# A change to a kernel

A Trainium2 kernel in raw Bass. Each change is traced through the code before it is run; then its result is given, and at the end why.

## The inputs

From the reference program:

~~~python
kernel_name = 'mk_xattn_ffn_d1_seqx_r2_d04c1f'
~~~

The reference program's inputs, by name, type and shape:

~~~text
x: float32 [8, 512, 512]
ctx_1024: float32 [8, 77, 512]
mask_BxSxS2_bk1: bool [8, 512, 77]
L0_xattn_W_merge: float32 [512, 512]
L0_xattn_b_merge: float32 [512]
L0_ffn_sim_matrix: float32 [512, 16]
L0_ffn_gates: float32 [16]
L0_ffn_q_proj: float32 [16, 512, 64]
L0_ffn_k_proj: float32 [16, 512, 64]
L0_ffn_v_proj: float32 [16, 512, 64]
L0_ffn_o_proj: float32 [16, 64, 512]
~~~

## The kernel

This version passes the check below. Parts that the changes do not touch are left out, as marked.

~~~python
from contextlib import ExitStack
import concourse.bass as bass
from concourse import mybir
ALU = mybir.AluOpType
ACT = mybir.ActivationFunctionType
AX = mybir.AxisListType
F32 = mybir.dt.float32
F32R = mybir.dt.float32r
U8 = mybir.dt.uint8
P = 128
NEG_INF = -1.0e9
CAUSAL_FILL = -1.0e30
# ... lines 13 to 25 stand in the diff
    def __init__(self):
        self.base, self.k, self.static = 0, 0, 0
    def step(self):
        self.k += 1
        return self.base + self.k
    def now(self):
        return self.base + self.k
    def bank(self):
        return (self.static + self.k - 1) % 2
    def enter(self, turn, per):
        assert per % 2 == 0
        self.first = self.base + self.k
        self.base, self.static, self.k = self.first + per * turn, self.first, 0
    def leave(self, per, turns):
        assert self.k == per, (self.k, per)
        self.base = self.static = self.first + per * turns
        self.k = 0
def products(a, b):
    return ((a[0], b[0]), (a[0], b[1]), (a[1], b[0]))
def cross_attention_then_experts_kernel(nc, x, ctx_in, mask, merge_t, bias, sim, gates, w_qkv, w_o, out):
    B, S, D = x.shape
    C = ctx_in.shape[1]
    E = sim.shape[1]
    DH = w_qkv.shape[2] // E // 3
    TILES = S // P
    KC = D // P
    Q3 = 3 * DH
    PAIRS = E // 2
    SLOTS = TILES * PAIRS
    OC = E * DH // P
    HALF = OC // 2
# ... lines 57 to 62 left out
    x2_dram = nc.dram_tensor("x2_scratch", (B, S, D), F32, kind="Internal").ap()
    whole = ExitStack()
    with whole:
        def alloc(stack):
            def sb(name, shape, dt=F32):
                return stack.enter_context(nc.sbuf_tensor(name, shape, dt))
            def ps(name):
                return stack.enter_context(nc.psum_tensor(name, [P, 512], F32))
            def sem(name):
                return stack.enter_context(nc.semaphore(name))
            def pair(name, shape):
                return (sb(name + "_hi", shape, F32R), sb(name + "_lo", shape, F32R))
            return sb, ps, sem, pair
        sb, _, sem, pair = alloc(whole)
        Wqkv = pair("Wqkv", [P, W_COLS])
        simn = pair("simn", [P, KC, E])
        ident = sb("ident", [P, P])
# ... lines 80 to 86 left out
        with first:
            sb, ps, sem, pair = alloc(first)
# ... lines 89 to 98 left out
            fill = sb("fill", [P, TILES, C])
# ... lines 100 to 116 left out
            stats = sb("stats", [P, TILES, 6])
            mv = sb("mv", [P, TILES, 2])
# ... lines 119 to 168 left out
            exp_done = sem("exp_done")
# ... lines 170 to 193 left out
            def turns(i, p):
                return i // 2 + 1 if isinstance(i, int) else (i - p) // 2 + 1
            def from_batch(i, least):
                return not isinstance(i, int) or i >= least
            with nc.Block() as block:
# ... lines 199 to 264 left out
                    def step(i, p, score, ahead, back):
                        if back:
                            pool.wait_ge(att_hi, i)
                            pool.tensor_tensor(att[1][:], att_f[:], att[0][:].bitcast(F32), ALU.subtract
                                               ).then_inc(att_lo, 1)
                        if score:
                            pool.wait_ge(ld_mask[p], 16 * turns(i, p))
                            pool.wait_ge(ctx_hi, i + 1)
                            if from_batch(i, 1):
                                pool.wait_ge(max_ready, i)
                            pool.tensor_tensor(ctx[p][1][0:C, :], CTX[p][:], ctx[p][0][0:C, :].bitcast(F32),
                                               ALU.subtract).then_inc(ctx_lo, 1)
                            masks(i, p)
                        if ahead:
                            power(i + 1, 1 - p)
                        if score:
                            pool.wait_ge(w_hi, i + 1)
                            dst = bass.ds(i * W_PIECE, W_PIECE)
                            pool.tensor_tensor(Wqkv[1][:, dst], stage[:], Wqkv[0][:, dst].bitcast(F32),
                                               ALU.subtract).then_inc(w_lo, 1)
# ... lines 285 to 364 left out
                def _(dve):
                    own = Seq()
                    def link(ins):
                        ins.then_inc(dve_own, 1)
                        dve.wait_ge(dve_own, own.step())
                    def lo(dst, src, hi, signal):
                        dve.tensor_tensor(dst, src, hi.bitcast(F32), ALU.subtract).then_inc(signal, 1)
# ... lines 372 to 412 left out
                    def step(i, p, score, ahead, back):
                        q = 1 - p
                        j = i - 1
                        if back:
                            dve.wait_ge(exp_done, TILES * i)
                            dve.reciprocal(row_inv[:], row_sum[:]).then_inc(inv_ready, 1)
# ... lines 419 to 454 left out
                    dve.tensor_scalar(neg_sig[:], gate_e[:], -1.0, None, ALU.mult).then_inc(const_ready, 1)
                    dve.wait_ge(ld_sim, 16)
                    dve.tensor_tensor(sim_sq[:], sim_f[:], sim_f[:], ALU.mult).then_inc(dve_init, 1)
                    dve.wait_ge(sim_summed, 1)
                    dve.tensor_scalar(sim_ss[:], psST[:, 0:E], NORM_FLOOR ** 2, None, ALU.max).then_inc(sim_summed, 1)
# ... lines 460 to 466 left out
                def _(pe):
# ... lines 468 to 475 left out
                    def move_x(m, p, c):
                        if c == 0:
                            pe.wait_ge(ld_x[p], 16 * turns(m, p))
# ... lines 479 to 496 left out
                    def step(i, p, score, ahead, back):
# ... lines 498 to 550 left out
        experts_block(nc, whole, alloc, x2_dram, w_o, out, Wqkv, simn, ident, ident_r, causal_r, rev, neg_sig,
                      neg_half, const_ready, (B, S, D, E, DH, TILES, KC, Q3, PAIRS, SLOTS, OC, HALF))
def experts_block(nc, whole, alloc, x2_dram, w_o, out, Wqkv, simn, ident, ident_r, causal_r, rev, neg_sig,
                  neg_half, const_ready, sizes):
# ... lines 555 to 575 stand in the diff
    stats = sb("b_stats", [P, 6])
    mv = sb("b_mv", [P, 2])
    pow_in = sb("pow_in", [P, 2])
    pow_tmp = sb("pow_tmp", [P, 2])
# ... lines 580 to 586 stand in the diff
    pick1 = sb("pick1", [P, E])
# ... lines 588 to 596 stand in the diff
    psM = ps("psM")
# ... lines 598 to 604 stand in the diff
    h_ready = sem("h_ready")
    moved = sem("moved")
    moved_hi = sem("moved_hi")
    moved_lo = sem("moved_lo")
    logits_moved, logitT_zero = sem("logits_moved"), sem("logitT_zero")
    qkv_summed = sem("qkv_summed")
    expert_added = sem("expert_added")
    nat_ready = sem("nat_ready")
# ... lines 613 to 627 stand in the diff
        body(1, True, True, True)
        with eng.Fori(0, LOOP) as n:
            for s, per in seqs:
                s.enter(n, per)
            body(n + 2, True, True, True)
            for s, per in seqs:
                s.leave(per, LOOP)
        body(B - 1, True, True, False)
        body(B, False, True, False)
    def job_lists(k, b, qkv, attn, last_prep):
        j, g = divmod(k, PAIRS)
        prepare = qkv and (last_prep or j < TILES - 1)
        return j, g, prepare
    def tile_copies(k, qkv, attn):
# ... lines 642 to 659 stand in the diff
            def store_y(b, i):
                sp.wait_ge(y_ready, TILES * (b - 1) + i + 1)
                sp.dma_start(row(out, b - 1, i), resid[i % 2][:]).then_inc(y_out[i % 2], 16)
            def load_resid(b, i):
                if not isinstance(b, int) or TILES * (b - 1) + i >= 2:
                    sp.wait_ge(y_out[i % 2], 16 * (2 * (b - 1) + i // 2))
# ... lines 666 to 674 stand in the diff
                    if attn and j == 2:
                        store_y(b, 0)
                        load_resid(b, 2)
# ... lines 678 to 686 left out
        def _(pool):
            def powers(t, p):
                pool.wait_ge(pow_asked, t + 1)
                pool.tensor_tensor(pow_out[p][:], pow_in[:], neg_half[:, 0:2], ALU.pow).then_inc(pow_done, 1)
# ... lines 691 to 734 stand in the diff
                act.wait_ge(moved, moves.step())
                act.activation(hT[p][0][:], psT[moves.bank()][:], ACT.Copy).then_inc(moved_hi, 1)
            def gate(t):
                act.wait_ge(gate_in_ready, t + 1)
                act.activation(gate_exp[:], gate_in[:], ACT.Exp).then_inc(gate_exp_ready, 1)
            def copy_logits():
                act.wait_ge(moved, moves.step())
                act.activation(logitT[0:E, :], psT[moves.bank()][0:E, 0:P], ACT.Copy).then_inc(moved_hi, 1)
            copy_h(0, 0)
# ... lines 744 to 778 stand in the diff
                        n = moves.step()
# ... lines 780 to 817 stand in the diff
                link(dve.reciprocal(pow_tmp[:, 1:2], pow_tmp[:, 0:1]))
                link(dve.scalar_tensor_tensor(out=pow_tmp[:, 1:2], in0=mv[:, 1:2], scalar=float(D),
                                              in1=pow_tmp[:, 1:2], op0=ALU.mult, op1=ALU.mult))
# ... lines 821 to 835 stand in the diff
                link(dve.tensor_reduce(g1[:, 0:1], logit[:], AX.X, ALU.max))
                link(dve.scalar_tensor_tensor(out=rank[:], in0=logit[:], scalar=g1[:, 0:1], in1=rev[:],
                                              op0=ALU.is_equal, op1=ALU.mult))
                link(dve.tensor_reduce(g1[:, 1:2], rank[:], AX.X, ALU.max))
                link(dve.tensor_scalar(pick1[:], rev[:], g1[:, 1:2], None, ALU.is_equal))
                link(dve.scalar_tensor_tensor(out=other[:], in0=pick1[:], scalar=CAUSAL_FILL, in1=logit[:],
                                              op0=ALU.mult, op1=ALU.add))
                link(dve.tensor_reduce(g1[:, 2:3], other[:], AX.X, ALU.max))
            def gates_2(t, p):
# ... lines 845 to 852 left out
                dve.tensor_scalar(gate_in[:], logit[:], 0.0, g1[:, 5:6], ALU.max, ALU.add).then_inc(gate_in_ready, 1)
                link(dve.scalar_tensor_tensor(out=chosen[:], in0=picks[:], scalar=g1[:, 4:5], in1=active[:],
                                              op0=ALU.mult, op1=ALU.add))
            def gates_3(t, p):
                dve.wait_ge(gate_exp_ready, t + 1)
                link(dve.tensor_tensor(chosen[:], chosen[:], gate_exp[:], ALU.mult))
                link(dve.tensor_reduce(g1[:, 6:7], chosen[:], AX.X, ALU.add))
                link(dve.reciprocal(g1[:, 7:8], g1[:, 6:7]))
# ... lines 861 to 867 stand in the diff
            gates_2(0, 0)
            gates_3(0, 0)
            def body(b, qkv, attn, prep):
                for k in range(SLOTS):
                    j, g, prepare = job_lists(k, b, qkv, attn, prep)
                    t = TILES * b + j
                    tp = j % 2
                    if qkv:
                        dve.wait_ge(qkv_summed, SLOTS * b + k + 1)
                        if g == 0:
                            dve.wait_ge(rw_ready, t + 1)
                        for e in range(2):
                            src = psQ[g % 4][:, e * Q3:(e + 1) * Q3]
                            w = RW[tp][:, 2 * g + e:2 * g + e + 1]
                            if g == 0:
                                dve.tensor_scalar(acc[e][:], src, w, None, ALU.mult).then_inc(expert_added, 1)
                            else:
                                dve.wait_ge(expert_added, 2 * (SLOTS * b + k) + e - 1)
                                dve.scalar_tensor_tensor(out=acc[e][:], in0=src, scalar=w, in1=acc[e][:],
                                                         op0=ALU.mult, op1=ALU.add).then_inc(expert_added, 1)
                    if qkv and g == PAIRS - 1:
# ... lines 889 to 962 stand in the diff
                for c in range(KC):
                    for n, (a, b) in enumerate(products(simn, hT[p])):
# ... lines 965 to 981 stand in the diff
                    tp = j % 2
                    if qkv:
                        n = SLOTS * b + k
                        if not isinstance(b, int) or n >= 4:
                            pe.wait_ge(expert_added, 2 * (n - 3))
                        for c in range(KC):
                            for m, (x, w) in enumerate(products(hT[tp], Wv)):
                                last = pe.matmul(psQ[g % 4][:, 0:PW], x[:, c * P:(c + 1) * P],
                                                 w[:, c, g * PW:(g + 1) * PW],
# ... lines 991 to 1011 stand in the diff
                            pe.wait_ge(moved_lo, qk3_moved)
                        cols = slice(0, (i + 1) * P)
                        for n, (q, kk) in enumerate(products(qkT, qkT)):
                            last = pe.matmul(psM[:, cols], q[:, 0, i * P:(i + 1) * P], kk[:, 1, cols],
                                             start=(n == 0), stop=(n == 2), skip_group_check=True)
                            if n == 0:
                                pe.matmul(psM[:, i * P:(i + 1) * P], ident_r[:], causal_r[:], start=False,
# ... lines 1019 to 1071 stand in the diff
    import numpy as _np
    import concourse.bacc as _bacc
    from concourse import mybir as _mybir
    from concourse.bass_utils import run_bass_kernel_spmd as _run
    E, D, DH = L0_ffn_q_proj.shape
# ... lines 1077 to 1079 left out
    qkv = _np.stack([_np.asarray(w) for w in (L0_ffn_q_proj, L0_ffn_k_proj, L0_ffn_v_proj)], 2)
# ... lines 1081 to 1093 left out
    for name, a in laid.items():
        a = _np.ascontiguousarray(a)
        arrays[f"in_{name}"] = a
        args.append(nc.dram_tensor(f"in_{name}", a.shape, _mybir.dt.from_np(a.dtype), kind="ExternalInput").ap())
    for i, (shape, dtype) in enumerate(_OUTS):
        dt = _mybir.dt.from_np(_np.dtype(dtype))
        args.append(nc.dram_tensor(f"out_{i}", shape, dt, kind="ExternalOutput").ap())
# ... lines 1101 to 1103 left out
~~~

## The check

Each version is built for the chip and then run in the instruction-level simulator with its race detector on. The run must end, and the outputs must be finite and agree with the reference within bounds. A version can fail by a data race, a semaphore race, a deadlock, NaN or inf, wrong values, a read of memory that it has not written, or a refusal by the build. The simulator fills memory that was never written with NaN and refuses most reads of bytes that still belong to an earlier tile.

## Change 1, to the kernel above

~~~diff
--- before.py
+++ after.py
@@ -13,13 +13,15 @@
 LN_EPS = 1e-5
 NORM_FLOOR = 1e-12
 HEAD_SCALE = 0.125
-SCORES_AT = {0: 0, 3: 1, 6: 2, 9: 3}
-PROBS_T_AT = {3: 0, 6: 1, 9: 2, 12: 3}
-VALUES_AT = {5: 0, 8: 1, 11: 2, 14: 3}
-MIX_AT = {6: 0, 9: 1, 19: 2, 23: 3}
-QK_T_AT = {1: 3, 14: 0, 21: 1, 30: 2}
-MIXED_T_AT = {14: (0, 0), 16: (0, 1), 19: (1, 0), 20: (1, 1), 23: (2, 0), 24: (2, 1), 27: (3, 0), 28: (3, 1)}
-PROJECT_AT = {16: (0, 0), 18: (0, 1), 21: (1, 0), 22: (1, 1), 25: (2, 0), 26: (2, 1), 29: (3, 0), 30: (3, 1)}
+SCORES_AT = {0: 0, 2: 1, 4: 2, 6: 3}
+PROBS_T_AT = {2: 0, 4: 1, 6: 2, 8: 3}
+GATES_AT = {1: 0, 3: 1, 5: 2, 7: 3}
+GATES_T_AT = {5: 0, 9: 1}
+VALUES_AT = {8: 0, 11: 1}
+QK_T_AT = {1: 3, 14: 0, 22: 1, 30: 2}
+MIX_AT = {10: (0, 0), 11: (0, 1), 12: (0, 2), 13: (0, 3),
+          18: (1, 0), 19: (1, 1), 20: (1, 2), 21: (1, 3)}
+PROJECT_AT = {13: (0, 0), 15: (0, 1), 17: (1, 0), 18: (1, 1), 21: (2, 0), 23: (2, 1), 25: (3, 0), 26: (3, 1)}
 STATS_SLOT, NORM_SLOT, H_T_SLOT, LOGITS_SLOT = 0, 1, 2, 4
 LOGITS_T_SLOT = 5
 class Seq:
@@ -555,21 +557,24 @@
     B, S, D, E, DH, TILES, KC, Q3, PAIRS, SLOTS, OC, HALF = sizes
     N_TILES = B * TILES
     PW = 2 * Q3
+    GK = 32 + E
     sb, ps, sem, pair = alloc(whole)
     Wo = pair("Wo", [P, OC, D])
-    wo_stage = [sb(f"wo_stage{p}", [P, D * 2]) for p in range(2)]
-    X2 = [sb(f"X2_{p}", [P, D]) for p in range(2)]
-    H = [sb(f"H{p}", [P, D]) for p in range(2)]
+    X2 = sb("X2", [P, D])
+    H = sb("H", [P, D])
     hT = [pair(f"hT{p}", [P, D]) for p in range(2)]
     acc = [sb(f"acc{k}", [P, Q3]) for k in range(2)]
     nat = [sb(f"nat{p}", [P, Q3]) for p in range(2)]
     qkT = pair("qkT", [DH, 2, S])
-    V = pair("V", [P, TILES, DH])
+    V = pair("V", [P, TILES, 2, DH])
     probs = [sb(f"probs{p}", [P, S]) for p in range(2)]
-    probsT = pair("probsT", [P, S])
-    attended = [sb(f"attended{p}", [P, DH]) for p in range(2)]
-    mixed = [sb(f"mixed{p}", [P, E, DH]) for p in range(2)]
-    mixedT = [pair(f"mixedT{p}", [P, HALF * P]) for p in range(2)]
+    probsT = [pair(f"probsT{h}", [P, (4 * h + 3) * P]) for h in range(2)]
+    attT = [sb(f"attT{h}", [P, 2 * P]) for h in range(2)]
+    gates_q = sb("gates_q", [P, (TILES + 1) * 64])
+    gatesT = sb("gatesT", [GK, S], F32R)
+    spread = sb("spread", [GK, OC, P], F32R)
+    mixed_f = [sb(f"mixed_f{p}", [P, 2, 2 * P]) for p in range(2)]
+    mixedT = pair("mixedT", [P, OC, 2 * P])
     resid = [sb(f"resid{p}", [P, D]) for p in range(2)]
     RW = [sb(f"RW{p}", [P, E]) for p in range(2)]
     RW_all = sb("RW_all", [P, N_TILES * E])
@@ -580,7 +585,7 @@
     pow_out = [sb(f"pow_out{p}", [P, 2]) for p in range(2)]
     neg_mx = [sb(f"neg_mx{p}", [P, 2]) for p in range(2)]
     p_sum = [sb(f"p_sum{p}", [P, 1]) for p in range(2)]
-    p_inv = sb("p_inv", [P, 1])
+    p_inv = [sb(f"p_inv{p}", [P, 1]) for p in range(2)]
     logitT = sb("logitT", [P, P])
     logit = sb("logit", [P, E])
     rank = sb("rank", [P, E])
@@ -588,9 +593,8 @@
     picks = sb("picks", [P, E])
     other = sb("other", [P, E])
     active = sb("active", [P, E])
-    chosen = sb("chosen", [P, E])
-    gate_in = sb("gate_in", [P, E])
-    gate_exp = sb("gate_exp", [P, E])
+    chosen = picks
+    gate_in, gate_exp = other, rank
     g1 = sb("g1", [P, 8])
     psQ = [ps(f"psQ{k}") for k in range(4)]
     psT = [ps(f"psT{k}") for k in range(2)]
@@ -598,7 +602,7 @@
     psO = ps("psO")
     ld_wo = [sem(f"ld_wo{p}") for p in range(2)]
     wo_hi, wo_lo = sem("wo_hi"), sem("wo_lo")
-    x2_in = [sem(f"x2_in{p}") for p in range(2)]
+    x2_in = sem("x2_in")
     res_in = [sem(f"res_in{p}") for p in range(2)]
     y_out = [sem(f"y_out{p}") for p in range(2)]
     pow_asked, pow_done = sem("pow_asked"), sem("pow_done")
@@ -613,15 +617,20 @@
     v_hi, v_lo = sem("v_hi"), sem("v_lo")
     scored = sem("scored")
     neg_max_ready = sem("neg_max_ready")
-    m_free = sem("m_free")
+    exp_done = sem("b_exp_done")
     valued = sem("valued")
-    mixed_ready = sem("mixed_ready")
+    inv_made = sem("inv_made")
+    gates_divided = sem("gates_divided")
+    attT_out = sem("attT_out")
+    mix_hi, mix_lo = sem("mix_hi"), sem("mix_lo")
+    spread_made = sem("spread_made")
     projected = sem("projected")
     y_ready = sem("y_ready")
     gate_in_ready, gate_exp_ready = sem("gate_in_ready"), sem("gate_exp_ready")
     rw_ready, rw_kept = sem("rw_ready"), sem("rw_kept")
     own2 = sem("own2")
-    MOVES, M_JOBS = 24, 8
+    MOVES, HIS = 26, 18
+    WO_EVERY = SLOTS // OC
     LOOP = B - 3
     def bodies(eng, body, seqs):
         body(0, True, False, True)
@@ -642,18 +651,21 @@
         if k in QK_T_AT and (attn if k == 1 else qkv):
             return QK_T_AT[k]
         return None
+    def place(i):
+        return slice((1 - i % 2) * P, (2 - i % 2) * P)
+    def keys_of(half, i):
+        blocks = 2 * (i - i % 2) + 3
+        return half[:].rearrange("p (s l) -> p s l", l=P)[:, 1 - i % 2:blocks:2, :]
+    def v_twice(i):
+        return nat[i % 2][:, 2 * DH:Q3].unsqueeze(1).broadcast_to([P, 2, DH])
     with nc.Block() as block:
         @block.sync
         def _(sp):
-            for n in range(2):
-                sp.dma_start(X2[n][:], x2_dram[0, n * P:(n + 1) * P, :]).then_inc(x2_in[n], 16)
-            wo_flat = w_o.rearrange("p c n -> p (c n)")
-            piece = 2 * D
-            for n in range(OC // 2):
+            sp.dma_start(X2[:], x2_dram[0, 0:P, :]).then_inc(x2_in, 16)
+            def load_wo(n):
                 if n >= 2:
                     sp.wait_ge(wo_lo, n - 1)
-                    sp.wait_ge(wo_hi, n - 1)
-                sp.dma_start(wo_stage[n % 2][:], wo_flat[:, n * piece:(n + 1) * piece]).then_inc(ld_wo[n % 2], 16)
+                sp.dma_start(mixed_f[n % 2][:].rearrange("p a l -> p (a l)"), w_o[:, n, :]).then_inc(ld_wo[n % 2], 16)
             def row(dram, b, t):
                 return dram.rearrange("b (t p) d -> (b t) p d", p=P)[bass.ds(TILES * b + t, 1)].rearrange(
                     "a p d -> p (a d)")
@@ -666,9 +678,12 @@
                 sp.dma_start(resid[i % 2][:], row(x2_dram, b - 1, i)).then_inc(res_in[i % 2], 16)
             def body(b, qkv, attn, prep):
                 for j in range(TILES):
-                    if qkv and (prep or j < 2):
+                    if qkv and (prep or j < TILES - 1):
                         sp.wait_ge(h_ready, TILES * b + j + 1)
-                        sp.dma_start(X2[j % 2][:], row(x2_dram, b, j + 2)).then_inc(x2_in[j % 2], 16)
+                        sp.dma_start(X2[:], row(x2_dram, b, j + 1)).then_inc(x2_in, 16)
+                    if not attn:
+                        for n in range(OC // TILES):
+                            load_wo(j * OC // TILES + n)
                     if attn and j == 0:
                         load_resid(b, 0)
                         load_resid(b, 1)
@@ -691,44 +706,63 @@
             def keep_gates(t, p):
                 pool.wait_ge(rw_ready, t + 1)
                 pool.tensor_copy(RW_all[:, bass.ds(t * E, E)], RW[p][:]).then_inc(rw_kept, 1)
+            pool.memset(gates_q[:], 0.0).then_inc(spread_made, 1)
             pool.memset(logitT[:], 0.0).then_inc(logitT_zero, 1)
             powers(0, 0)
-            wo_hi_f = Wo[0][:].rearrange("p c n -> p (c n)")
-            wo_lo_f = Wo[1][:].rearrange("p c n -> p (c n)")
-            for n in range(OC // 2):
-                pool.wait_ge(wo_hi, n + 1)
-                cols = slice(n * 2 * D, (n + 1) * 2 * D)
-                pool.tensor_tensor(wo_lo_f[:, cols], wo_stage[n % 2][:], wo_hi_f[:, cols].bitcast(F32),
-                                   ALU.subtract).then_inc(wo_lo, 1)
+            done = 1
+            for p in range(2):
+                pool.memset(probs[p][:], 0.0).then_inc(spread_made, 1)
+                done += 1
+            pool.wait_ge(spread_made, done)
+            for sign, base in (None, None), (1, 0), (-1, DH - 1):
+                for p in range(2):
+                    for row in (0, 32):
+                        rows = probs[p][row:row + E, :].rearrange("k (c m) -> k c m", m=P)
+                        if sign is None:
+                            pool.memset(rows, 1.0).then_inc(spread_made, 1)
+                        else:
+                            shift = sign * 2 * DH * p * OC // 2
+                            pool.affine_select(out=rows, in_=rows, compare_op=ALU.is_ge, fill=0.0, base=base + shift,
+                                               pattern=[[sign * 2 * DH, OC // 2], [sign, P]],
+                                               channel_multiplier=-sign * DH).then_inc(spread_made, 1)
+                        done += 1
+                pool.wait_ge(spread_made, done)
+            for p in range(2):
+                pool.tensor_copy(spread[:, p * OC // 2:(p + 1) * OC // 2, :],
+                                 probs[p][0:GK, :].rearrange("k (c m) -> k c m", m=P)).then_inc(spread_made, 1)
             keep_gates(0, 0)
-            jobs = Seq()
             def body(b, qkv, attn, prep):
-                values_job = {}
                 for k in range(SLOTS):
                     j, g, prepare = job_lists(k, b, qkv, attn, prep)
                     t = TILES * b + j
                     if prepare and g == STATS_SLOT:
                         powers(t + 1, (j + 1) % 2)
-                    if attn and k in SCORES_AT:
-                        jobs.step()
-                    if attn and k in VALUES_AT:
-                        values_job[VALUES_AT[k]] = jobs.step()
+                    if not attn and k % WO_EVERY == 0:
+                        n = k // WO_EVERY
+                        pool.wait_ge(wo_hi, n + 1)
+                        pool.tensor_tensor(Wo[1][:, n, :], mixed_f[n % 2][:].rearrange("p a l -> p (a l)"),
+                                           Wo[0][:, n, :].bitcast(F32), ALU.subtract).then_inc(wo_lo, 1)
+                    if attn and k in GATES_AT:
+                        i = GATES_AT[k]
+                        a = TILES * (b - 1) + i
+                        pool.wait_ge(inv_made, a + 1)
+                        pool.wait_ge(rw_kept, a + 1)
+                        twice = gates_q[:, i * 64:(i + 1) * 64].rearrange("p (r e) -> p r e", r=2)[:, :, 0:E]
+                        rw = RW_all[:, bass.ds(a * E, E)].unsqueeze(1).broadcast_to([P, 2, E])
+                        inv = p_inv[i % 2][:].unsqueeze(2).broadcast_to([P, 2, E])
+                        pool.tensor_tensor(twice, rw, inv, ALU.mult).then_inc(gates_divided, 1)
                     if attn and k in MIX_AT:
-                        i = MIX_AT[k]
-                        a = TILES * (b - 1) + i
-                        pool.wait_ge(m_free, values_job[i])
-                        pool.wait_ge(rw_kept, a + 1)
-                        if not isinstance(b, int) or a >= 2:
-                            pool.wait_ge(projected, 2 * (a - 1))
-                        rw = RW_all[:, bass.ds(a * E, E)].unsqueeze(2).broadcast_to([P, E, DH])
-                        at = attended[i % 2][:].unsqueeze(1).broadcast_to([P, E, DH])
-                        pool.tensor_tensor(mixed[i % 2][:], at, rw, ALU.mult).then_inc(mixed_ready, 1)
+                        h, u = MIX_AT[k]
+                        pool.wait_ge(mix_hi, 2 * TILES * (b - 1) + 4 * h + u + 1)
+                        pair_of = slice(2 * u, 2 * u + 2)
+                        pool.tensor_tensor(mixedT[1][:, pair_of, :], mixed_f[u % 2][:],
+                                           mixedT[0][:, pair_of, :].bitcast(F32), ALU.subtract).then_inc(mix_lo, 1)
                     if prepare and g == PAIRS - 1:
                         keep_gates(t + 1, (j + 1) % 2)
-            bodies(pool, body, [(jobs, M_JOBS)])
+            bodies(pool, body, [])
         @block.scalar
         def _(act):
-            moves, jobs = Seq(), Seq()
+            moves = Seq()
             def copy_h(t, p):
                 if not isinstance(t, int) or t >= 2:
                     act.wait_ge(qkv_summed, PAIRS * (t - 1))
@@ -744,35 +778,26 @@
             act.wait_ge(logitT_zero, 1)
             copy_logits()
             gate(0)
-            wo_hi_f = Wo[0][:].rearrange("p c n -> p (c n)")
-            for n in range(OC // 2):
-                act.wait_ge(ld_wo[n % 2], 16 * (n // 2 + 1))
-                act.activation(wo_hi_f[:, n * 2 * D:(n + 1) * 2 * D], wo_stage[n % 2][:], ACT.Copy
-                               ).then_inc(wo_hi, 1)
             def body(b, qkv, attn, prep):
                 for k in range(SLOTS):
                     j, g, prepare = job_lists(k, b, qkv, attn, prep)
                     t = TILES * b + j
                     if prepare and g == H_T_SLOT:
                         copy_h(t + 1, (j + 1) % 2)
+                    if not attn and k % WO_EVERY == 0:
+                        n = k // WO_EVERY
+                        act.wait_ge(ld_wo[n % 2], 16 * (n // 2 + 1))
+                        act.activation(Wo[0][:, n, :], mixed_f[n % 2][:].rearrange("p a l -> p (a l)"), ACT.Copy
+                                       ).then_inc(wo_hi, 1)
                     if attn and k in PROBS_T_AT:
                         i = PROBS_T_AT[k]
-                        a = TILES * (b - 1) + i
                         n = moves.step()
                         act.wait_ge(moved, n)
-                        if not isinstance(b, int) or a >= 1:
-                            act.wait_ge(valued, a)
-                        act.activation(probsT[0][:, 0:(i + 1) * P], psT[moves.bank()][:, 0:(i + 1) * P],
+                        if not isinstance(b, int) or b >= 2:
+                            act.wait_ge(valued, 2 * (b - 2) + i // 2 + 1)
+                        act.activation(keys_of(probsT[i // 2][0], i),
+                                       psT[moves.bank()][:, 0:(i + 1) * P].rearrange("p (s l) -> p s l", l=P),
                                        ACT.Copy).then_inc(moved_hi, 1)
-                    if attn and k in SCORES_AT:
-                        i = SCORES_AT[k]
-                        jobs.step()
-                        act.wait_ge(neg_max_ready, TILES * (b - 1) + i + 1)
-                        act.activation(probs[i % 2][:, 0:(i + 1) * P], psM[:, 0:(i + 1) * P], ACT.Exp,
-                                       bias=neg_mx[i % 2][:, 1:2], scale=HEAD_SCALE,
-                                       accum_out=p_sum[i % 2][:]).then_inc(m_free, 1)
-                    if attn and k in VALUES_AT:
-                        jobs.step()
                     i = tile_copies(k, qkv, attn)
                     if i is not None:
                         bt = b - 1 if k == 1 else b
@@ -780,38 +805,56 @@
                         act.wait_ge(moved, n)
                         if not isinstance(b, int) or bt >= 1:
                             act.wait_ge(scored, TILES * bt)
-                            act.wait_ge(valued, TILES * bt)
+                            act.wait_ge(valued, 2 * bt)
                         src = psT[moves.bank()][0:DH, 0:2 * P].rearrange("p (a s) -> p a s", a=2)
                         act.activation(qkT[0][:, :, i * P:(i + 1) * P], src, ACT.Copy).then_inc(moved_hi, 1)
-                        act.activation(V[0][:, i, :], nat[i % 2][:, 2 * DH:Q3], ACT.Copy).then_inc(v_hi, 1)
-                    if attn and k in MIXED_T_AT:
-                        i, h = MIXED_T_AT[k]
-                        a = TILES * (b - 1) + i
+                        act.activation(V[0][:, i, :, :], v_twice(i), ACT.Copy).then_inc(v_hi, 1)
+                    if attn and k in GATES_T_AT:
+                        h = GATES_T_AT[k]
                         n = moves.step()
                         act.wait_ge(moved, n)
-                        if not isinstance(b, int) or a >= 1:
-                            act.wait_ge(projected, 2 * (a - 1) + h + 1)
-                        act.activation(mixedT[h][0][:], psT[moves.bank()][:], ACT.Copy).then_inc(moved_hi, 1)
+                        act.activation(gatesT[:, h * 2 * P:(h + 1) * 2 * P], psT[moves.bank()][0:GK, 0:2 * P], ACT.Copy
+                                       ).then_inc(moved_hi, 1)
+                    if attn and k in MIX_AT:
+                        h, u = MIX_AT[k]
+                        act.wait_ge(moved_lo, moves.step())
+                        if h == 1:
+                            act.wait_ge(projected, 8 * (b - 1) + 3 + u // 2)
+                        elif not isinstance(b, int) or b >= 2:
+                            act.wait_ge(projected, 8 * (b - 2) + 7 + u // 2)
+                        act.activation(mixedT[0][:, 2 * u:2 * u + 2, :], mixed_f[u % 2][:], ACT.Copy).then_inc(mix_hi, 1)
                     if prepare and g == LOGITS_SLOT:
                         copy_logits()
+                    if attn and k in SCORES_AT:
+                        i = SCORES_AT[k]
+                        act.wait_ge(neg_max_ready, TILES * (b - 1) + i + 1)
+                        if isinstance(b, int) and b == 1 and i < 2:
+                            act.wait_ge(spread_made, 17)
+                        act.activation(probs[i % 2][:, 0:(i + 1) * P], psM[:, 0:(i + 1) * P], ACT.Exp,
+                                       bias=neg_mx[i % 2][:, 1:2], scale=HEAD_SCALE,
+                                       accum_out=p_sum[i % 2][:]).then_inc(exp_done, 1)
+                    if attn and k in VALUES_AT:
+                        h = VALUES_AT[k]
+                        act.wait_ge(valued, 2 * (b - 1) + h + 1)
+                        act.activation(attT[h][:], psM[:, 0:2 * P], ACT.Copy).then_inc(attT_out, 1)
                     if prepare and g == LOGITS_SLOT + 2:
                         gate(t + 1)
-            bodies(act, body, [(moves, MOVES), (jobs, M_JOBS)])
+            bodies(act, body, [(moves, MOVES)])
         @block.vector
         def _(dve):
-            own, moves, jobs = Seq(), Seq(), Seq()
+            own, moves, his = Seq(), Seq(), Seq()
             def link(ins):
                 ins.then_inc(own2, 1)
                 dve.wait_ge(own2, own.step())
             def lo(dst, cols, dst_hi, view=None):
-                n = moves.step()
+                moves.step()
                 bank = psT[moves.bank()]
                 src = bank[:, cols] if view is None else view(bank)
-                dve.wait_ge(moved_hi, n)
+                dve.wait_ge(moved_hi, his.step())
                 dve.tensor_tensor(dst, src, dst_hi.bitcast(F32), ALU.subtract).then_inc(moved_lo, 1)
-            def row_stats(t, p):
-                dve.wait_ge(x2_in[p], 16 * turns(t, p))
-                dve.bn_stats(stats[:], X2[p][:])
+            def row_stats(t):
+                dve.wait_ge(x2_in, 16 * (t + 1))
+                dve.bn_stats(stats[:], X2[:])
                 dve.drain()
                 link(dve.bn_aggr(mv[:], stats[:]))
                 link(dve.tensor_scalar(pow_tmp[:, 0:1], mv[:, 1:2], LN_EPS, None, ALU.add))
@@ -821,15 +864,14 @@
                 dve.tensor_copy(pow_in[:, 0:1], pow_tmp[:, 0:1])
                 dve.tensor_scalar(pow_in[:, 1:2], pow_tmp[:, 1:2], NORM_FLOOR ** 2, None, ALU.max
                                   ).then_inc(pow_asked, 1)
-            def turns(t, p):
-                return t // 2 + 1 if isinstance(t, int) else (t - p) // 2 + 1
             def normalise(t, p):
                 dve.wait_ge(pow_done, t + 1)
-                dve.tensor_scalar(H[p][:], X2[p][:], mv[:, 0:1], pow_out[p][:, 0:1], ALU.subtract, ALU.mult
+                dve.tensor_scalar(H[:], X2[:], mv[:, 0:1], pow_out[p][:, 0:1], ALU.subtract, ALU.mult
                                   ).then_inc(h_ready, 1)
             def gates_1(t, p):
                 dve.wait_ge(logits_moved, t + 1)
                 n = moves.step()
+                his.step()
                 dve.scalar_tensor_tensor(out=logit[:], in0=psT[moves.bank()][:, P:P + E], scalar=pow_out[p][:, 1:2],
                                          in1=neg_sig[:], op0=ALU.mult, op1=ALU.add).then_inc(moved_lo, 1)
                 dve.wait_ge(moved_lo, n)
@@ -861,7 +903,7 @@
                 if not isinstance(t, int) or t >= 2:
                     dve.wait_ge(rw_kept, t - 1)
                 dve.tensor_scalar(RW[p][:], chosen[:], g1[:, 7:8], None, ALU.mult).then_inc(rw_ready, 1)
-            row_stats(0, 0)
+            row_stats(0)
             normalise(0, 0)
             lo(hT[0][1][:], slice(0, D), hT[0][0][:])
             gates_1(0, 0)
@@ -889,74 +931,82 @@
                         dve.wait_ge(expert_added, 2 * (SLOTS * b + k + 1))
                         dve.tensor_tensor(nat[tp][:], acc[0][:], acc[1][:], ALU.add).then_inc(nat_ready, 1)
                     if prepare and g == STATS_SLOT:
-                        row_stats(t + 1, 1 - tp)
+                        row_stats(t + 1)
                     if prepare and g == NORM_SLOT:
                         normalise(t + 1, 1 - tp)
-                    if prepare and g == H_T_SLOT + 1:
+                    if prepare and g == H_T_SLOT:
                         lo(hT[1 - tp][1][:], slice(0, D), hT[1 - tp][0][:])
-                    if attn and k - 1 in PROBS_T_AT:
-                        cols = slice(0, (PROBS_T_AT[k - 1] + 1) * P)
-                        lo(probsT[1][:, cols], cols, probsT[0][:, cols])
-                    i = tile_copies(k - 1, qkv, attn)
-                    if i is not None:
-                        bt = b - 1 if k == 2 else b
-                        lo(qkT[1][:, :, i * P:(i + 1) * P], None, qkT[0][:, :, i * P:(i + 1) * P],
+                    if attn and k in PROBS_T_AT:
+                        i = PROBS_T_AT[k]
+                        lo(keys_of(probsT[i // 2][1], i), None, keys_of(probsT[i // 2][0], i),
+                           lambda bank: bank[:, 0:(i + 1) * P].rearrange("p (s l) -> p s l", l=P))
+                    n = tile_copies(k, qkv, attn)
+                    if n is not None:
+                        bt = b - 1 if k == 1 else b
+                        lo(qkT[1][:, :, n * P:(n + 1) * P], None, qkT[0][:, :, n * P:(n + 1) * P],
                            lambda bank: bank[0:DH, 0:2 * P].rearrange("p (a s) -> p a s", a=2))
-                        dve.wait_ge(v_hi, TILES * bt + i + 1)
-                        dve.tensor_tensor(V[1][:, i, :], nat[i % 2][:, 2 * DH:Q3], V[0][:, i, :].bitcast(F32),
+                        dve.wait_ge(v_hi, TILES * bt + n + 1)
+                        dve.tensor_tensor(V[1][:, n, :, :], v_twice(n), V[0][:, n, :, :].bitcast(F32),
                                           ALU.subtract).then_inc(v_lo, 1)
-                    if attn and k - 1 in MIXED_T_AT:
-                        h = MIXED_T_AT[k - 1][1]
-                        lo(mixedT[h][1][:], slice(0, HALF * P), mixedT[h][0][:])
-                    if prepare and g == LOGITS_SLOT + 1:
+                    if attn and k in GATES_T_AT:
+                        h = GATES_T_AT[k]
+                        where = (slice(32, GK), slice(h * 2 * P, (h + 1) * 2 * P))
+                        lo(gatesT[where], None, gatesT[where], lambda bank: bank[32:GK, 0:2 * P])
+                    if attn and k in MIX_AT:
+                        h, u = MIX_AT[k]
+                        m = 8 * (b - 1) + 4 * h + u + 1
+                        dve.wait_ge(moved, moves.step())
+                        dve.wait_ge(attT_out, 2 * (b - 1) + h + 1)
+                        if not isinstance(b, int) or m > 2:
+                            dve.wait_ge(mix_lo, m - 2)
+                        else:
+                            dve.wait_ge(wo_lo, OC)
+                        dve.tensor_tensor(mixed_f[u % 2][:],
+                                          psT[moves.bank()][:].rearrange("p (c l) -> p c l", c=2),
+                                          attT[h][:].unsqueeze(1).broadcast_to([P, 2, 2 * P]), ALU.mult
+                                          ).then_inc(moved_lo, 1)
+                    if prepare and g == LOGITS_T_SLOT:
                         gates_1(t + 1, 1 - tp)
-                    if prepare and g == LOGITS_SLOT + 2:
+                    if prepare and g == LOGITS_T_SLOT + 1:
                         gates_2(t + 1, 1 - tp)
-                    if prepare and g == LOGITS_SLOT + 3:
+                    if prepare and g == LOGITS_T_SLOT + 2:
                         gates_3(t + 1, 1 - tp)
                     if attn and k in SCORES_AT:
                         i = SCORES_AT[k]
-                        jobs.step()
                         dve.wait_ge(scored, TILES * (b - 1) + i + 1)
                         link(dve.tensor_reduce(neg_mx[i % 2][:, 0:1], psM[:, 0:(i + 1) * P], AX.X, ALU.max,
                                                negate=True))
                         dve.tensor_scalar(neg_mx[i % 2][:, 1:2], neg_mx[i % 2][:, 0:1], HEAD_SCALE, None, ALU.mult
                                           ).then_inc(neg_max_ready, 1)
-                    if attn and k in VALUES_AT:
-                        i = VALUES_AT[k]
+                    if attn and k in GATES_AT:
+                        i = GATES_AT[k]
                         a = TILES * (b - 1) + i
-                        dve.wait_ge(valued, a + 1)
-                        link(dve.reciprocal(p_inv[:], p_sum[i % 2][:]))
+                        dve.wait_ge(exp_done, a + 1)
                         if not isinstance(b, int) or a >= 2:
-                            dve.wait_ge(mixed_ready, a - 1)
-                        jobs.step()
-                        dve.tensor_scalar(attended[i % 2][:], psM[:, 0:DH], p_inv[:], None, ALU.mult
-                                          ).then_inc(m_free, 1)
+                            dve.wait_ge(gates_divided, a - 1)
+                        dve.reciprocal(p_inv[i % 2][:], p_sum[i % 2][:]).then_inc(inv_made, 1)
                     if attn and k - 1 in PROJECT_AT and PROJECT_AT[k - 1][1] == 1:
                         i = PROJECT_AT[k - 1][0]
                         a = TILES * (b - 1) + i
                         dve.wait_ge(projected, 2 * a + 2)
                         dve.wait_ge(res_in[i % 2], 16 * (2 * (b - 1) + i // 2 + 1))
                         dve.tensor_tensor(resid[i % 2][:], psO[:], resid[i % 2][:], ALU.add).then_inc(y_ready, 1)
-            bodies(dve, body, [(own, OWN_STEPS), (moves, MOVES), (jobs, M_JOBS)])
+            bodies(dve, body, [(own, OWN_STEPS), (moves, MOVES), (his, HIS)])
         @block.tensor
         def _(pe):
-            moves, jobs = Seq(), Seq()
-            def next_bank(ready, value):
+            moves, his = Seq(), Seq()
+            def next_bank(ready, value, has_high=True):
                 n = moves.step()
+                if has_high:
+                    his.step()
                 if not isinstance(n, int) or n >= 3:
                     pe.wait_ge(moved_lo, n - 2)
                 pe.wait_ge(ready, value)
                 return psT[moves.bank()]
-            def next_job():
-                n = jobs.step()
-                if not isinstance(n, int) or n >= 2:
-                    pe.wait_ge(m_free, n - 1)
-                return n
-            def move_h(t, p):
+            def move_h(t):
                 bank = next_bank(h_ready, t + 1)
                 for c in range(KC):
-                    last = pe.transpose(bank[:, c * P:(c + 1) * P], H[p][:, c * P:(c + 1) * P], ident[:])
+                    last = pe.transpose(bank[:, c * P:(c + 1) * P], H[:, c * P:(c + 1) * P], ident[:])
                 last.then_inc(moved, 1)
             def sum_logits(p, h_moved):
                 bank = next_bank(moved_lo, h_moved)
@@ -965,17 +1015,17 @@
                         last = pe.matmul(bank[0:E, 0:P], a[:, c, :], b[:, c * P:(c + 1) * P],
                                          start=(c == 0 and n == 0), stop=(c == KC - 1 and n == 2))
                 last.then_inc(moved, 1)
-                return bank, moves.now()
+                return bank, his.now()
             def move_logits(bank, job):
                 pe.wait_ge(moved_hi, job)
                 pe.transpose(bank[:, P:2 * P], logitT[:], ident[:]).then_inc(logits_moved, 1)
-            move_h(0, 0)
+            move_h(0)
             move_logits(*sum_logits(0, moves.now()))
             Wv = [w[:].rearrange("p (c n) -> p c n", c=KC) for w in Wqkv]
             def body(b, qkv, attn, prep):
                 before = moves.now()
                 h_moved = logits = qk3_moved = None
-                probs_moved, scores_job, mixed_moved = {}, {}, {}
+                probs_moved, gates_in_place = {}, {}
                 for k in range(SLOTS):
                     j, g, prepare = job_lists(k, b, qkv, attn, prep)
                     t = TILES * b + j
@@ -991,21 +1041,50 @@
                                                  start=(c == 0 and m == 0), stop=(c == KC - 1 and m == 2))
                         last.then_inc(qkv_summed, 1)
                     if prepare and g == H_T_SLOT:
-                        move_h(t + 1, 1 - tp)
+                        move_h(t + 1)
                         h_moved = moves.now()
                     if prepare and g == LOGITS_T_SLOT:
                         move_logits(*logits)
                     if attn and k in PROBS_T_AT:
                         i = PROBS_T_AT[k]
-                        bank = next_bank(m_free, scores_job[i])
+                        bank = next_bank(exp_done, TILES * (b - 1) + i + 1)
                         for s in range(i + 1):
                             last = pe.transpose(bank[:, s * P:(s + 1) * P], probs[i % 2][:, s * P:(s + 1) * P],
                                                 ident[:])
                         last.then_inc(moved, 1)
                         probs_moved[i] = moves.now()
+                    i = tile_copies(k, qkv, attn)
+                    if i is not None:
+                        bank = next_bank(nat_ready, TILES * (b - 1 if k == 1 else b) + i + 1)
+                        for s in range(2):
+                            last = pe.transpose(bank[:, s * P:(s + 1) * P], nat[i % 2][:, s * DH:s * DH + P],
+                                                ident[:])
+                        last.then_inc(moved, 1)
+                        if k == 1:
+                            qk3_moved = moves.now()
+                    if attn and k in GATES_T_AT:
+                        h = GATES_T_AT[k]
+                        bank = next_bank(gates_divided, TILES * (b - 1) + 2 * h + 2)
+                        for s in range(2):
+                            last = pe.transpose(bank[:, place(s)], gates_q[:, (2 * h + s) * 64:(2 * h + s + 2) * 64],
+                                                ident[:])
+                        last.then_inc(moved, 1)
+                        gates_in_place[h] = moves.now()
+                    if attn and k in MIX_AT:
+                        h, u = MIX_AT[k]
+                        if isinstance(b, int) and b == 1 and (h, u) == (0, 0):
+                            pe.wait_ge(spread_made, 17)
+                        bank = next_bank(moved_lo, gates_in_place[h], has_high=False)
+                        for s in range(2):
+                            last = pe.matmul(bank[:, s * 2 * P:(s + 1) * 2 * P], spread[:, 2 * u + s, :],
+                                             gatesT[:, h * 2 * P:(h + 1) * 2 * P], start=True, stop=True)
+                        last.then_inc(moved, 1)
                     if attn and k in SCORES_AT:
                         i = SCORES_AT[k]
-                        scores_job[i] = next_job()
+                        if i > 0:
+                            pe.wait_ge(exp_done, TILES * (b - 1) + i)
+                        elif not isinstance(b, int) or b >= 2:
+                            pe.wait_ge(attT_out, 2 * (b - 1))
                         if i == 0:
                             pe.wait_ge(moved_lo, before)
                         if i == TILES - 1:
@@ -1019,53 +1098,39 @@
                                           stop=False, skip_group_check=True)
                         last.then_inc(scored, 1)
                     if attn and k in VALUES_AT:
-                        i = VALUES_AT[k]
-                        next_job()
-                        pe.wait_ge(moved_lo, probs_moved[i])
-                        pe.wait_ge(v_lo, TILES * (b - 1) + i + 1)
-                        for s in range(i + 1):
-                            for n, (x, v) in enumerate(products(probsT, V)):
-                                last = pe.matmul(psM[:, 0:DH], x[:, s * P:(s + 1) * P], v[:, s, :],
-                                                 start=(s == 0 and n == 0), stop=(s == i and n == 2))
+                        h = VALUES_AT[k]
+                        if h == 0:
+                            pe.wait_ge(exp_done, TILES * b)
+                        else:
+                            pe.wait_ge(attT_out, 2 * (b - 1) + 1)
+                        pe.wait_ge(moved_lo, probs_moved[2 * h + 1])
+                        pe.wait_ge(v_lo, TILES * (b - 1) + 2 * h + 2)
+                        last_keys = 2 * h + 1
+                        order = [(0, n) for n in range(2)] + [(s, n) for s in range(last_keys, 0, -1) for n in range(3)]
+                        order.append((0, 2))
+                        for m, (s, n) in enumerate(order):
+                            cols = slice(0, P if s == last_keys else 2 * P)
+                            v, x = products(V, probsT[h])[n]
+                            last = pe.matmul(psM[:, cols], v[:, s, :, :].rearrange("p r d -> p (r d)"),
+                                             x[:, s * 2 * P:s * 2 * P + cols.stop],
+                                             start=(m == 0), stop=(m == len(order) - 1), skip_group_check=True)
                         last.then_inc(valued, 1)
-                    i = tile_copies(k, qkv, attn)
-                    if i is not None:
-                        bank = next_bank(nat_ready, TILES * (b - 1 if k == 1 else b) + i + 1)
-                        for s in range(2):
-                            last = pe.transpose(bank[:, s * P:(s + 1) * P], nat[i % 2][:, s * DH:s * DH + P],
-                                                ident[:])
-                        last.then_inc(moved, 1)
-                        if k == 1:
-                            qk3_moved = moves.now()
-                    if attn and k in MIXED_T_AT:
-                        i, h = MIXED_T_AT[k]
-                        bank = next_bank(mixed_ready, TILES * (b - 1) + i + 1)
-                        flat = mixed[i % 2][:].rearrange("p e d -> p (e d)")
-                        for c in range(HALF):
-                            last = pe.transpose(bank[:, c * P:(c + 1) * P],
-                                                flat[:, (h * HALF + c) * P:(h * HALF + c + 1) * P], ident[:])
-                        last.then_inc(moved, 1)
-                        mixed_moved[i, h] = moves.now()
                     if prepare and g == LOGITS_SLOT:
                         logits = sum_logits(1 - tp, h_moved)
                     if attn and k in PROJECT_AT:
-                        i, h = PROJECT_AT[k]
+                        i, part = PROJECT_AT[k]
                         a = TILES * (b - 1) + i
-                        pe.wait_ge(moved_lo, mixed_moved[i, h])
-                        if h == 0:
-                            if isinstance(b, int) and a == 0:
-                                pass
-                            else:
-                                pe.wait_ge(y_ready, a)
-                        pe.wait_ge(wo_lo, OC // 2)
-                        for c in range(HALF):
-                            for n, (x, w) in enumerate(products(mixedT[h], Wo)):
-                                last = pe.matmul(psO[:], x[:, c * P:(c + 1) * P], w[:, h * HALF + c, :],
-                                                 start=(h == 0 and c == 0 and n == 0),
-                                                 stop=(h == 1 and c == HALF - 1 and n == 2))
+                        pe.wait_ge(mix_lo, 8 * (b - 1) + 4 * (i // 2) + 2 * part + 2)
+                        if part == 0 and not (isinstance(b, int) and a == 0):
+                            pe.wait_ge(y_ready, a)
+                        pe.wait_ge(wo_lo, OC)
+                        for c in range(part * HALF, (part + 1) * HALF):
+                            for n, (x, w) in enumerate(products(mixedT, Wo)):
+                                last = pe.matmul(psO[:], x[:, c, place(i)], w[:, c, :],
+                                                 start=(c == 0 and n == 0), stop=(c == OC - 1 and n == 2))
                         last.then_inc(projected, 1)
-            bodies(pe, body, [(moves, MOVES), (jobs, M_JOBS)])
-OWN_STEPS = 4 * (4 + 6 + 4 + 3) + 4 + 4
+            bodies(pe, body, [(moves, MOVES), (his, HIS)])
+OWN_STEPS = 4 * (4 + 6 + 4 + 3) + 4
 _OUTS = [((8, 512, 512), 'float32')]
 def kernel(x, ctx_1024, mask_BxSxS2_bk1, L0_xattn_W_merge, L0_xattn_b_merge, L0_ffn_sim_matrix, L0_ffn_gates,
            L0_ffn_q_proj, L0_ffn_k_proj, L0_ffn_v_proj, L0_ffn_o_proj):
~~~

### Trace

1. The diff in order.
- Schedule tables: scores, probs, values, qk, mix and project slots move; GATES_AT, GATES_T_AT are new, MIXED_T_AT goes.
- Buffers: wo_stage, attended, mixed go; X2 and H become single; V, probsT, mixedT are reshaped; attT, gates_q, gatesT, spread, mixed_f are new; p_inv is doubled; chosen, gate_in, gate_exp become aliases.
- Semaphores: m_free and mixed_ready go; b_exp_done, inv_made, gates_divided, attT_out, mix_hi, mix_lo, spread_made come. MOVES=26, HIS=18, OWN_STEPS loses 4.
- SP: one X2 buffer; w_o is staged through mixed_f in body 0.
- Pool: builds spread in probs, lowers Wo, divides gates, makes the mix low part.
- ACT: Wo high, probsT, V twice, gatesT, mixedT, Exp, attT.
- DVE: `lo` now waits on a separate `his` sequence and runs in the same slot k as PE's move, not one slot later.
- PE: gates transposes, spread matmuls in psT, transposed values product in psM, projection in psO.

2. Sizes. TILES=4; HEAD_SCALE 0.125 suits DH=64. The old mixedT was HALF*P and fills a 512-column bank, so HALF=4, OC=8, E=16, PAIRS=8, SLOTS=32. Then GK=48, WO_EVERY=4, and mixed_f is 2*256=512 columns = D.

3. Do the counts agree? Moves per full body: 4 H, 4 logits, 4 probs, 4 qk, 2 gates, 8 mix = 26. His leaves out the mix: 18. Both are even, as `enter` asserts. DVE links: 4*(4+6+4+3) plus 4 in scores; the reciprocal's link is gone, so 72 is right.

4. Does it fit? Bytes per partition: Wqkv 98304, Wo 32768, simn and ident 1024, hT 8192, acc and nat 3072, qkT 8192, probs and resid 8192, X2 and H 4096, RW_all 2048, V 4096, probsT 10240, attT 2048, gates_q 1280, gatesT 2048, spread 4096, mixed_f 4096, mixedT 16384, logitT 512. That is 210688. With ident_r and causal_r at 512 each it is 211712, and the small tiles add roughly 800 unpadded: about 212500 against about 208 KiB. Their declarations are partly left out, so only a narrow fit can be stated.

5. Spread construction. spread_made: gates_q 1, probs 2 gives 3; three rounds of four give 15; two copies give 17. Both `pool.wait_ge(spread_made, done)` and the outside waits for 17 match. Rows 16:32 come from the probs memset, and the copy reads 0:48, all written.

6. Wo staging. `load_wo(2)` waits wo_lo 1, which Pool gives at k=0 of body 0 after wo_hi. That covers ACT's read too. The X2 load for each j precedes load_wo, so DVE's statistics do not wait on Wo. The first mix product waits wo_lo 8 before overwriting mixed_f. No cycle is found.

7. gates_q. The h=0, s=1 transpose reads columns 64:192, which includes tile 2's columns. Pool writes tile 2 at k=5. Does anything order them? Pool waits inv_made for tile 2, from DVE's reciprocal at k=5, placed after the gates `lo`. That `lo` was meant to wait for moved_hi after this transpose. Whether it does depends on which number `lo` takes, so the move order must be traced.

8. Move order, body 1, k=4 and k=5 (j=0, prepare true). PE at k=4: probs transpose (i=1), then at the end `logits = sum_logits(...)`; call its move n and his number h. Its bank is A. PE at k=5: `move_logits(*logits)` waits moved_hi h and transposes into A columns 128:256, then GATES_T h=0 takes move n+1, his h+1, bank B.
ACT: at k=4 probs, then copy_logits (move n, moved_hi h); at k=5 gatesT from move n+1, bank B. This agrees with PE.

9. DVE at k=4: the probs `lo` only. At k=5 the printed order is `if attn and k in GATES_T_AT: lo(gatesT...)`, then the MIX branch, and only then `if prepare and g == LOGITS_T_SLOT: gates_1(...)`. Thus the gates `lo` calls `moves.step()` and gets n, bank A, and `his.step()` gets h. gates_1 gets n+1 and bank B. The two are swapped against PE and ACT.

10. What does that `lo` wait for? Only moved_hi >= h, met by copy_logits. It reads A rows 32:48, columns 0:256, while PE's `pe.transpose(bank[:, P:2 * P], logitT...)` writes A columns 128:256. That transpose signals logits_moved, on which DVE waits only later, in gates_1. PE starts it after the same moved_hi h, so nothing orders the pair. It is also the same bank and quadrant, which the Trainium skill's PSUM page names as a collision between two engines.

11. The same `lo` reads and writes gatesT[32:48, 0:256]. ACT writes gatesT[0:48, 0:256] after moved n+1, with no wait on DVE and no wait by DVE on its h+1. This is a second unordered pair, in SBUF. In body 1 the DVE read may also find gatesT unwritten, which would be a read of memory that it has not written. Step 7's protection falls too: the reciprocal no longer follows PE's gates transpose, so Pool's write of tile 2 and that read are unordered as well.

12. Could an indirect wait save step 10? DVE's earlier waits at k=5 are qkv_summed for this slot, issued by PE before move_logits, and expert_added, its own increments; rw_ready does not apply as g=5. exp_done for tile 2 comes after the `lo`. No wait reaches logits_moved or moved n+1.

13. Does the swap hang? gates_1 waits logits_moved, which PE gives without needing moved_lo n+1. Then moved_lo goes on counting. PE's gates move waits moved_lo n-1, and gates_divided for tiles 0 and 1, which Pool gives from k=1 and k=3. So it runs on, and gates_1 reads B's columns 128:144, gate transposes in place of logits: wrong values. The same swap recurs at k=13 and k=21, where MIX precedes gates_1 on DVE while logits were summed at k=12 and k=20.

14. Earlier moves. Body 0 has no gates or mix; its qk copies sit at g=6, so the order agrees. Body 1 at k=1 (qk) and k=2 (H, then probs) agrees on all three engines. k=5 is the first disagreement.

15. Weighing. The unordered PE/DVE and ACT/DVE accesses at body 1, k=5 exist on every schedule and come before any wrong value reaches an output. A read of unwritten gatesT depends on timing. The narrow space sum leaves a small chance of a build refusal. The forecast is a data race.

Verdict before the run: it fails with a data race (chance of passing: 4 in 100).

### Result

The version failed with a data race.

~~~text
PsumBankConflict: PSUM bank conflict (core 0): DVE READ(psT1) and the earlier PE WRITE(psT1) both use PSUM bank 5, partitions 32-63, and nothing orders them: the earlier instruction is PE instruction #1065 and engine DVE is only synchronized with PE instructions through #1064.
Prior Instruction I-5766 :  PE Matmult wait:S[moved_hi]>=18 out=[dt.float32@psT1_set+128:[[512, 128], [1, 128]]] in=[dt.float32@ident_set:[[128, 128], [1, 128]], dt.float32@logitT_set:[[128, 128], [1, 128]]] start_tensor_calc=True stop_tensor_calc=True is_transpose=True tile_size=(128, 128) tile_position=(0, 0)  update:S[logits_moved]++1
Current Instruction I-3244 : DVE TensorTensor wait:S[moved_hi]>=18 out=[dt.float32r@gatesT_set+16384:[[512, 16], [1, 256]]] in=[dt.float32@psT1_set+16384:[[512, 16], [1, 256]], dt.float32@gatesT_set+16384:[[512, 16], [1, 256]]] op=AluOpType.subtract  update:S[moved_lo]++1
~~~

## Trying a fix

Step 9 found this fault. At k=5, DVE I-3244 (the gates lo) takes move 18 on psT1 and moved_hi 18, which belong to the logits; PE I-5766 writes that bank. gates_1 must take its move first, which also cures k=13 and k=21.

~~~diff
--- before.py
+++ after.py
@@ -937,4 +937,6 @@
                     if prepare and g == H_T_SLOT:
                         lo(hT[1 - tp][1][:], slice(0, D), hT[1 - tp][0][:])
+                    if prepare and g == LOGITS_T_SLOT:
+                        gates_1(t + 1, 1 - tp)
                     if attn and k in PROBS_T_AT:
                         i = PROBS_T_AT[k]
@@ -966,6 +968,4 @@
                                           attT[h][:].unsqueeze(1).broadcast_to([P, 2, 2 * P]), ALU.mult
                                           ).then_inc(moved_lo, 1)
-                    if prepare and g == LOGITS_T_SLOT:
-                        gates_1(t + 1, 1 - tp)
                     if prepare and g == LOGITS_T_SLOT + 1:
                         gates_2(t + 1, 1 - tp)
~~~

With gates_1 ahead of the gates and mix branches, DVE takes moves in the order of PE and ACT at k=5, 13 and 21. PE issues move_logits before those moves, so the earlier wait on logits_moved closes no cycle. MOVES, HIS, OWN_STEPS and the space are unchanged. The remaining risk is a second fault in the mix, values or staging code that the first one hid, including the parts left out; the printed waits there trace cleanly. Chance of passing: 86 in 100.

The patched version passed the check.

The pass confirms that the check finds no fault with `gates_1` ahead of the `probsT`, gates and mix branches; the patched version was not run on a chip. The patch cures the fault and gives up no part of the change. On DVE the gates and mix work of k=5, 13 and 21 now stands behind `logits_moved`, as the move order requires. Directly before `if attn and k in GATES_T_AT:` would serve as well.

## Why change 1 failed

An engine's place in the `Seq` order fixes the bank and the count it waits for, so a bank's consumers must step in PE's order.

Before the change DVE ran the probs, qk and mixed `lo` branches one slot after PE's moves (`k - 1 in PROBS_T_AT`), while PE issued `sum_logits` after those moves of its slot. `gates_1`, one slot later and behind those branches, therefore matched. The change moved the branches into PE's own slot and left `gates_1` behind them.

A chip would be harmed. The Trainium skill's PSUM page says a TensorE write and a VectorE read on one bank and quadrant at once raise `PSUM_COLLISION`, and by the code the subtraction takes the wrong bank anyway.

The trace in hindsight. The trace's forecast was right, and steps 8 to 10 decided it.

Step 13 is too sure in "gates_1 reads B's columns 128:144, gate transposes". `gates_1` waits on `logits_moved`, which PE signals before the gates transposes, so those columns may still hold older data.

The gatesT and gates_q pairs of step 11 follow from the code, but no message reported them. The patched version has neither, since its gates `lo` waits for its own `moved_hi`.

Step 6 is false in "so DVE's statistics do not wait on Wo". SP issues in order, so the X2 load of j=2 stands behind `load_wo(2)` and `load_wo(3)`, which wait for `wo_lo` 1 and 2. Pool gives those at k=0 and k=4 of body 0, so there is still no cycle.

Step 4 rested on left-out declarations for its fit. The run shows that the build accepted the version.

To carry over. When engines count moves through shared banks by program position, write out per slot the order in which each engine takes its numbers. Do this above all where a change moves a consumer into the producer's slot: two branches that fire in one slot must stand in the order in which PE issues their moves.
